# A change to a kernel

A Trainium2 kernel in raw Bass. Each change is traced through the code before it is run; then its result is given, and at the end why.

## The inputs

The reference program's inputs, by name, type and shape:

~~~text
x: float32 [16, 128, 256]
ctx_2048: float32 [16, 128, 256]
mask_BxSx4224_bf0: bool [16, 128, 528]
L0_xattn_wq: float32 [256, 256]
L0_xattn_wk: float32 [256, 256]
L0_xattn_wv: float32 [256, 256]
L0_xattn_wo: float32 [256, 256]
L0_ffn_wa: float32 [256, 16]
L0_ffn_rg: float32 [16, 256, 128]
L0_ffn_rgb: float32 [16, 128]
L0_ffn_rw1: float32 [16, 256, 128]
L0_ffn_rb1: float32 [16, 128]
L0_ffn_rw2: float32 [16, 128, 256]
L0_ffn_rb2: float32 [16, 256]
L0_ffn_sg: float32 [2, 256, 128]
L0_ffn_sgb: float32 [2, 128]
L0_ffn_sw1: float32 [2, 256, 128]
L0_ffn_sb1: float32 [2, 128]
L0_ffn_sw2: float32 [2, 128, 256]
L0_ffn_sb2: float32 [2, 256]
L1_xattn_Wq: float32 [128, 128]
L1_xattn_bq: float32 [128]
L1_xattn_Wk: float32 [32, 128]
L1_xattn_bk: float32 [32]
L1_xattn_Wv: float32 [32, 128]
L1_xattn_bv: float32 [32]
L1_xattn_Wo: float32 [128, 128]
L1_xattn_bo: float32 [128]
L1_ffn_W_up: float32 [1024, 256]
L1_ffn_W_gate: float32 [1024, 256]
L1_ffn_W_down: float32 [256, 1024]
~~~

## The kernel

This version passes the check below. Parts that the changes do not touch are left out, as marked.

~~~python
from contextlib import ExitStack
import numpy as np
import concourse.bass as bass
from concourse import mybir
ALU = mybir.AluOpType
ACT = mybir.ActivationFunctionType
AX = mybir.AxisListType
F32 = mybir.dt.float32
BF16 = mybir.dt.bfloat16
F16 = mybir.dt.float16
U32 = mybir.dt.uint32
I32 = mybir.dt.int32
P = 128
B = 16
D = 256
DB = D // P
GB = 4
NG = B // GB
TOK = GB * P
E = 16
ES = 18
F = 128
DE = 1024
EB = DE // P
H = 16
KV = 4
HD = P // H
T = D
TERMS = 3
ROWS = 48
X_SCALE = 1024.0
SPLIT_TOP = 8192.0
TINY = 1e-12
LN_EPS = 1e-5
QUANT_EPS = 1e-8
THIRDS = 3
ET = ES // THIRDS
CHUNKS = 3 * THIRDS
EW = 6 * D
BLOCKS = 2 * B + E
# ... lines 41 to 47 stand in the diff
LATE = SHARED_FIRST + PAIRS
AHEAD = 2
STARTS = 2 * NG + 3
OWNERS = STARTS + 7
TAILS = OWNERS + 4
QUARTERS = 4
LOADS = [u for u in UNITS if u[0] == "routed" or u[2] == 0]
XT_SLOTS = 6
WS_SLOTS = 4
YO_SLOTS = 3
def load_of(i):
    kind, n, _ = UNITS[i]
    return LOADS.index((kind, n, 0))
LAST_USER = {load_of(i): i for i in range(len(UNITS))}
def rows_in(l):
    return sum((16 if LOADS[k][0] == "shared" else 32) for k in range(l % XT_SLOTS, l + 1, XT_SLOTS))
def stage_of(what, i):
    if i >= LATE:
        return what + "5"
    return "downr" if what == "down" and UNITS[i][0] == "routed" else what
PAIRS_C = GB // 2
SPG = PAIRS_C * KV
DVE_SPLITS = (0, 1, 3)
STEPS = NG * SPG
def pauses(s):
    g, o = divmod(s, SPG)
    return o == SPG - 1 and 1 <= g <= NG - 2 or o == 0 and 2 <= g <= NG - 1
def scores():
    at, t = [], 0
    for s in range(STEPS + 2):
        room = 0 if pauses(s) else STEPS if s > STEPS else min(2, max(0, s - 2 - t))
        at.append(list(range(t, min(t + room, STEPS))))
        t += len(at[-1])
    return at
def front():
    p = [("rows0", 0), ("xt", 0), ("q", 0), ("rows0", 1), ("mags", 0), ("k", 0), ("mags", 1), ("mags", 2), ("s", 0), ("mags", 3)]
    mags = {(0, "v"): (4,), (0, "pt"): (5, 6), (0, "q"): (7, 8)}
    high = {(0, "kv1"): (0,), (1, "pt"): (1,), (1, "k"): (2,), (1, "kv1"): (3,), (2, "pt"): (4,), (2, "k"): (5,), (3, "pt"): (6,),
            (3, "route"): (7,)}
    sent = {(2, "pt"): (0,), (2, "k"): (1, 2), (2, "kv1"): (3,), (3, "pt"): (4,), (3, "at"): (5,), (3, "gates"): (6,),
            (3, "split_keys"): (7,)}
    for g in range(NG):
        later = [("xt", g + 1)] if g + 1 < NG else []
        later += [("v", g), ("pt", g)]
        later += [("q", g + 1)] if g + 1 < NG else []
        later += [("xt2", g - 1)] if g else []
        later += [("at", g)]
        later += [("k", g + 1)] if g + 1 < NG else []
        later += [("scales",)] if g == 0 else []
        later += [("route", g - 1), ("gates", g - 1)] if g else []
        later += [("o", g)]
        later += [("rows0", g + 2)] if g + 2 < NG else []
        later += [("s", g + 1)] if g + 1 < NG else []
        ranked = [("rank", g - 1)] if g else []
        if g + 1 < NG:
            later += [("rows1", g), ("kv1", g), ("split_keys", g)] + ranked
        else:
            later += [("kv1", g)] + ranked + [("ahead", n) for n in range(AHEAD)] + [("rows1", g), ("split_keys", g)]
        later += [("spot", g - 1)] if g else []
        for piece in later:
            p += [piece] + [("mags", n) for n in mags.get((g, piece[0]), ())] + [("high", n) for n in high.get((g, piece[0]), ())]
# ... lines 109 to 124 stand in the diff
    for i in range(len(UNITS)):
        p += [("down", i)]
        if i + 2 < len(UNITS):
            p += [("hidden", i + 2)]
        p += [("evict", i)]
# ... lines 130 to 136 stand in the diff
    side = [[], [], [], []]
    if g == 0 and o in (2, 3):
        for k in range(2):
            side[2 + k] += [("quant", 2, 2 * (o - 2) + k)]
    if g + 1 < NG:
        t = GB * (g + 1)
        if o == 1:
            for n in range(GB):
                side[n] += [("combine", t + n)]
            side[2] += [("rows2", t // 2)]
        if o == 2:
            side[0] += [("rows2", t // 2 + 1)]
        if o == 3:
            side[0] += [("keys", g + 1)]
            side[1] += [("q1", t)]
            side[2] += [("q1r", t)]
            side[3] += [("q1", t + 1)]
        if o == 4:
            side[0] += [("q1r", t + 1)]
            side[1] += [("q1", t + 2)]
            side[2] += [("q1r", t + 2)]
            side[3] += [("q1", t + 3)]
        if o == 5:
            side[0] += [("q1r", t + 3)]
            side[3] += [("gather", 2 * g + 4), ("gather", 2 * g + 5)] if g + 2 < NG else []
    if g:
        n = 2 * (g - 1)
        if o == 0:
            side[3] += [("inv", n)]
        if o == 1:
            side[3] += [("nd", n)]
        if o == 2 and g < NG:
            side[1] += [("o1", n)]
            side[2] += [("o1s", n)]
        if o == 4:
            side[1] += [("inv", n + 1)]
        if o == 5:
            side[1] += [("nd", n + 1)]
        if o == 6:
            side[1] += [("o1", n + 1)]
            side[2] += [("o1s", n + 1)]
            side[3] += [("rows4", g - 1)]
    if pauses(s):
        if o:
            e = EB * (g - 1)
            side[0] += [("xt4", g - 1)]
            side[1] += [("ffn", e)]
            side[2] += [("ffn", e + 1), ("prod", e), ("ffn", e + 2)]
            side[3] += [("prod", e + 1), ("ffn", e + 3), ("prod", e + 2)]
        else:
            e = EB * (g - 2)
            side[0] += [("ffn", e + 4), ("prod", e + 3), ("ffn", e + 5)]
            side[1] += [("prod", e + 4), ("ffn", e + 6), ("prod", e + 5)]
            side[2] += [("ffn", e + 7), ("prod", e + 6), ("prod", e + 7)]
            side[3] += [("down4", 2 * g - 4), ("down4", 2 * g - 3), ("down4s", g - 2)]
    return side
def attention():
    p, flushed, last = [], set(), -1
    for s, steps in enumerate(scores()):
        going, side = s < STEPS, around(s)
        tiles = [(t, k) for t in steps for k in range(4)]
        each = len(tiles) // 4
        for n in range(4):
            if n == 1 and s % 2 == 0 and 0 < s <= STEPS:
                p += [("mt", s // 2 - 1)]
            if going:
                p += [("max", KV * s + n)]
            for t, k in tiles[each * n:each * n + each]:
                behind = t > 0 and t - 1 not in flushed
                if behind and k % 2 == 0:
                    p += [("pv", 2 * (t - 1) + k // 2)]
                p += [("st", 4 * t + k)]
                if behind and k == 2:
                    p += [("take", t - 1)]
                last = t
            if pauses(s) and n < 2 and last not in flushed:
                p += [("pv", 2 * last + n)]
                if n:
                    p += [("take", last)]
                    flushed.add(last)
# ... lines 217 to 233 left out
def tiles_of(piece):
# ... lines 235 to 241 left out
    if what in ("route", "rank", "turned", "total"):
# ... lines 243 to 245 left out
    if what == "blocks":
# ... lines 247 to 249 left out
    if what == "ahead" or what == "hidden" and n >= AHEAD:
        parts = 2 if UNITS[n][0] == "routed" else 1
        return [(stage_of(m, n), n, "st" if n >= LATE else "main", 1, parts) for m in ("gate", "up")]
    if what == "down":
        return [(stage_of("down", n), n, "st" if n >= LATE else "main", 1, 1)]
    if what == "ct":
        return [("ct", n, "main", 1, 1)]
    if what == "tails":
        return [("tails5", n, "st", 1, 2)]
    if what == "wsum":
        return [("wsum5", n, "st", 1, 1)]
    if what == "q1":
        return [("q1", n, "max", 1, 2)]
# ... lines 263 to 279 left out
class Ring:
    def __init__(self):
        self.bank, self.full, self.empty, self.parts, self.after, self.counter = {}, {}, {}, {}, {}, {}
        owner, at, filled, emptied = {}, dict.fromkeys(RINGS, 0), {}, {}
        for piece in PIECES:
            for stage, n, ring, size, parts in tiles_of(piece):
# ... lines 286 to 289 left out
                filled[counter] = filled.get(counter, 0) + 1
                emptied[stage] = emptied.get(stage, 0) + parts
# ... lines 292 to 310 left out
def build(nc, a):
    with ExitStack() as ctx:
# ... lines 313 to 324 left out
        raw = part(wqkvo, 0, 2048)
# ... lines 326 to 345 left out
        wsum, wscale, half, ffn_c = sb("wsum", [P, 3, 2]), sb("wscale", [P, 3]), sb("half", [P, 3, 2]), sb("ffn_c", [P, 4])
        stats = [sb(f"stats{n}", [P, B, 6]) for n in range(2)]
        mv = [sb(f"mv{n}", [P, B, 2]) for n in range(2)]
        var = [sb(f"var{n}", [P, B]) for n in range(2)]
        rstd = [sb(f"rstd{n}", [P, B]) for n in range(2)]
        nmax, rsum, rinv = sb("nmax", [P, B]), sb("rsum", [P, B]), sb("rinv", [P, B])
# ... lines 352 to 355 left out
        topw = sb("topw", [P, B, 2])
        hot = sb("hot", [P, B, 2, E])
        comb = sb("comb", [P, B, ES])
        cnt, cnt_sum = sb("cnt", [P, B, E], BF16), sb("cnt_sum", [P, E])
        cum = sb("cum", [P, NG + 1, E], BF16)
        places = sb("places", [P, B, E])
        spotf, spot = sb("spotf", [P, 2 * GB]), sb("spot", [P, 2 * B], U32)
        moved = sb("moved", [P, E])
        posf, pos = sb("posf", [P, 2 * B]), sb("pos", [P, 2 * B], U32)
        need, blocks_of, blocks_row = sb("need", [E, E]), sb("blocks_of", [E, 1]), sb("blocks_row", [E, E])
        total = sb("total", [E, 1])
# ... lines 367 to 371 left out
        Vs = sb("Vs", [P, B * 2 * KV * (HD + 1) + 32 - HD - 1])
# ... lines 373 to 375 left out
        acc = sb("acc", [P, B, D])
        xrow = sb("xrow", [P, 4096])
        rows = part(xrow, 0, 4096, F16).rearrange("p (b k) -> p b k", b=B)
# ... lines 379 to 397 left out
        XT = [part(RS, 512 * k, 512, F16).rearrange("p (c n) -> p c n", c=4) for k in range(XT_SLOTS)]
# ... lines 399 to 403 left out
        ranks_by_choice = part(RS, 7168, 512).rearrange("p (n e) -> p n e", n=2 * B)
        late_places = part(RS, 7680, 256).rearrange("p (b e) -> p b e", b=B)
# ... lines 406 to 425 left out
        xd = nc.dram_tensor("rows_scratch", [B * P, 2 * D], F16, kind="Internal").ap()
# ... lines 427 to 429 left out
        qd = nc.dram_tensor("q_scratch", [B, TERMS, P, T], BF16, kind="Internal").ap()
        ud = nc.dram_tensor("inv_scratch", [B // 2, KV, KV, 2, T], F32, kind="Internal").ap()
# ... lines 432 to 448 left out
        xt_in = sems("xt_in", XT_SLOTS)
# ... lines 450 to 492 left out
        def _(sp):
# ... lines 494 to 504 left out
                experts = slice(third * ET, (third + 1) * ET)
                w = a[("wg", "wu", "w2")[m]][experts]
                if m == 2:
                    sp.dma_start(W_raw[:, experts, m, :], w.rearrange("e f d -> f e d")).then_inc(w_chunk[c], 16)
                else:
                    for d in range(DB):
                        sp.dma_start(W_raw[:, experts, m, d * F:(d + 1) * F],
                                     w[:, d * P:(d + 1) * P, :].rearrange("e p f -> p e f")).then_inc(w_chunk[c], 16)
            load_x(0)
            for dst, src in ((wq0, "wq0"), (wk0, "wk0")):
                sp.dma_start(dst, a[src].rearrange("(b p) e -> p b e", p=P)).then_inc(w_attn0, 16)
            load_ctxT(0)
            load_x(1)
            for dst, src in ((wv0, "wv0"), (wo0, "wo0")):
                sp.dma_start(dst, a[src].rearrange("(b p) e -> p b e", p=P)).then_inc(w_attn0v, 16)
            load_ctx(0)
            sp.dma_start(gb[:], a["gb"]).then_inc(w_small, 16)
            sp.dma_start(ub[:], a["ub"]).then_inc(w_small, 16)
            load_chunk(6)
            load_ctxT(1)
            for dst, src in ((wk1, "wk1"), (wk1r, "wk1r"), (wv1, "wv1"), (bk1, "bk1"), (rope, "rope")):
                sp.dma_start(dst[:], a[src]).then_inc(w_small, 16)
            sp.dma_start(bv1[:], a["bv1"].broadcast_to([P, KV * HD])).then_inc(w_small, 16)
            load_chunk(7)
            load_ctx(1)
            load_x(2)
            load_chunk(8)
            load_x(3)
            sp.dma_start(wa[:], a["wa"].rearrange("(b p) e -> p b e", p=P)).then_inc(w_small, 16)
            sp.dma_start(b2[:], a["b2"]).then_inc(w_small, 16)
            sp.dma_start(iota_e[:], a["iota"].broadcast_to([P, E])).then_inc(w_small, 16)
            for c in range(3):
                load_chunk(c)
            from_rows = {}
            def load_rows(l):
                kind, n, _ = LOADS[l]
                slot = l % XT_SLOTS
                if l >= XT_SLOTS:
                    last = LAST_USER[l - XT_SLOTS]
                    sp.wait_ge(*full(stage_of("up", last), last))
                if kind == "shared":
                    sp.wait_ge(xd_stored[n // 2], 16)
                    sp.dma_start_transpose(XT[slot], xd[2 * P * n:2 * P * (n + 1), :]).then_inc(xt_in[slot], 16)
                    return
                if n == 0:
                    sp.wait_ge(xs_zeroed, 16)
                    sp.wait_ge(scattered, 16 * 2 * B)
                    sp.wait_ge(*empty("blocks", 0, 2))
                if n % 2 == 0:
                    _, from_rows[n] = nc.values_load_multi_w_load_instructions(
                        from_of[0:1, 2 * n:2 * n + 4], engines=[mybir.EngineType.SP], min_val=0, max_val=E * REGION - P,
                        skip_runtime_bounds_check_because="a block ends in its expert's region and begins there or in the zeros ahead of it; it is 0 where no expert holds it")
                for b in range(2):
                    first = from_rows[n - n % 2][2 * (n % 2) + b]
                    sp.dma_start_transpose(XT[slot][:, :, b * P:(b + 1) * P], xs[bass.ds(first, P), :]).then_inc(xt_in[slot], 16)
            def first_routed_rows():
                for l in range(SHARED_FIRST // 2, SHARED_FIRST // 2 + XT_SLOTS):
                    load_rows(l)
            def load_raw(n):
                if n:
                    sp.wait_ge(tern_done, QUARTERS * n)
                else:
                    sp.wait_ge(*full("o", B // 2 - 1))
                sp.dma_start(raw, a[("wup", "wgate", "wdown")[n]]).then_inc(raw_in, 16)
            def at(g):
                if g + 2 < NG:
                    sp.wait_ge(*full("s", 2 * g + 1))
                    load_ctxT(g + 2)
                if g == 0:
                    for c in range(3, 6):
                        load_chunk(c)
                    for dst, src in ((wq1, "wq1"), (wq1r, "wq1r"), (bq1, "bq1"), (bo1, "bo1")):
                        sp.dma_start(dst[:], a[src]).then_inc(w_queries, 16)
                    for q in range(KV):
                        sp.dma_start(wo1[32 * q:32 * q + 32, :], a["wo1"].rearrange("(r q h) e -> q r h e", r=HD, q=KV)[q])\
                            .then_inc(w_queries, 16)
                if g == 1:
                    sp.wait_ge(zeroed, 4)
                    sp.dma_start(xs.rearrange("(e r) k -> r e k", e=E)[0:P], part(zero, 0, 256, F16).rearrange("p (o k) -> p o k", o=1)
                                 .broadcast_to([P, E, 2 * D])).then_inc(xs_zeroed, 16)
# ... lines 585 to 591 stand in the diff
                    sp.wait_ge(*full("at", 2 * g + 1))
                    load_ctx(g + 2)
                sp.wait_ge(row_lo, g + 1)
                sp.dma_start(xd[TOK * g:TOK * (g + 1), :].rearrange("(n p) k -> p n k", p=P), rows[:, GB * g:GB * g + GB, :])\
                    .then_inc(xd_stored[g], 16)
                sp.wait_ge(k_split, g + 1)
# ... lines 598 to 604 stand in the diff
                if kind == "routed":
                    sp.wait_ge(*empty("downr", i))
                    sp.dma_start(ys[2 * P * n:2 * P * (n + 1), :].rearrange("(b p) k -> p b k", p=P), yo[:, n % YO_SLOTS, :, :])\
                        .then_inc(y_stored[n % YO_SLOTS], 16)
            def keys(g):
                sp.wait_ge(k_stored[g], 16)
                if g >= 2:
                    sp.wait_ge(*full("st", 4 * (SPG * (g - 1) - 1) + 3))
                elif g:
                    sp.wait_ge(k_split, NG)
                else:
                    sp.wait_ge(w_low, 2 * CHUNKS)
                if g:
                    sp.wait_ge(*full("smax", 64 * (g - 1)))
                for i in range(2):
                    if g < 2:
                        at = 64 * i + ROWS
                        sp.dma_start(KS[g][at:at + 2, :, :, :].rearrange("r b h (x k) -> r (b h x) k", k=P),
                                     ones[0:2, :].rearrange("p (o k) -> p o k", o=1).broadcast_to([2, PAIRS_C * KV * T // P, P]))\
                            .then_inc(k_stacked, 16)
                    for r, term in enumerate((0, 0, 0, 1, 1, 2)):
                        sp.dma_start(KS[g % 2][64 * i + 8 * r:64 * i + 8 * r + 8, :, :, :].rearrange("d b h k -> d b (h k)"),
                                     kd[g, term].rearrange("(b i) d h k -> i d b (h k)", i=2)[i]).then_inc(k_stacked, 16)
            def q1(n):
                g, j = divmod(n, GB)
                i, p = j % 2, j // 2
                sp.wait_ge(q_split[i], n // 2 + 1)
                if g >= 2:
                    sp.wait_ge(*full("st", 4 * (SPG * (g - 1) - 1) + 3))
                if g:
                    sp.wait_ge(*full("smax", 64 * (g - 1) + 32 * p))
                if n == 0:
                    for k in range(NG):
                        sp.wait_ge(xd_stored[k], 16)
                if g == 0:
                    for r, term in enumerate((0, 1, 2, 0, 1, 0)):
                        at = 64 * i + HD * r
                        sp.dma_start(QS[0][at:at + HD, p, :, :].rearrange("r h k -> r (h k)"), qsplit[:, j, term, :])\
                            .then_inc(q_stacked[j], 16)
                else:
                    sp.dma_start(qd[n].rearrange("t p k -> p t k"), qsplit[:, j, :, :]).then_inc(q_stored[i], 16)
                    if i:
                        stacked_queries(n - 1)
                        stacked_queries(n)
            def stacked_queries(n):
                g, j = divmod(n, GB)
                i, p = j % 2, j // 2
                sp.wait_ge(q_stored[i], 16 * ((n - GB) // 2 + 1))
                flat = qd[n].rearrange("t (d h) k -> (t d) (h k)", h=H)
                for r0, count in ((0, 3), (3, 2), (5, 1)):
                    at = 64 * i + HD * r0
                    sp.dma_start(QS[g % 2][at:at + HD * count, p, :, :].rearrange("r h k -> r (h k)"), flat[0:HD * count])\
                        .then_inc(q_stacked[j], 16)
            def take(t):
                if t % KV != KV - 1:
                    return
                g, p = divmod(t // KV, PAIRS_C)
                sp.wait_ge(*empty("pv", t))
                for q in range(KV):
                    sp.dma_start(inv[32 * q:32 * q + 32, p, :], U[p][32 * q + HD:32 * q + HD + 1, :, :, :].rearrange("r h i k -> r (h i k)"))\
                        .then_inc(sums_in[p], 16)
                if g:
                    sp.wait_ge(*full("o1", 2 * (g - 1) + p))
                for q in range(KV):
                    sp.dma_start(num[32 * q:32 * q + 32, 2 * p:2 * p + 2, :].rearrange("r i k -> r (i k)"),
                                 U[p][32 * q:32 * q + HD, :, :, :].rearrange("r h i k -> r (h i k)")).then_inc(nd_in[p], 16)
            def inverses(n):
                g, p = divmod(n, PAIRS_C)
                sp.wait_ge(den_inv, n + 1)
                sp.dma_start(ud[n].rearrange("q h i (c k) -> (q h i c) k", k=64), inv[:, p, :]).then_inc(inv_stored, 16)
                sp.wait_ge(inv_stored, 16 * (n + 1))
                if g:
                    sp.wait_ge(normed, 2 * (n - 2) + 2)
                for q in range(KV):
                    sp.dma_start(den[32 * q:32 * q + 32, 2 * p:2 * p + 2, :].rearrange("r i k -> r (i k)"),
                                 ud[n, q].rearrange("(o h) i k -> o h (i k)", o=1).broadcast_to([HD, KV, 2 * T])).then_inc(nd_in[p], 16)
            def down4(g):
                sp.wait_ge(*empty("down4", 2 * g + 1))
                sp.dma_start(a["out"][GB * g:GB * g + GB].rearrange("b s d -> s b d"), acc[:, GB * g:GB * g + GB, :]).then_inc(stored, 16)
            does = dict(at=at, split_keys=split_keys, rowsin=first_routed_rows, raw=load_raw, down=down, evict=evict, keys=keys, q1r=q1, take=take,
# ... lines 685 to 690 left out
        def _(pool):
# ... lines 692 to 762 left out
            def gather(n):
# ... lines 764 to 769 left out
                for t in (2 * n, 2 * n + 1):
                    for k in range(2):
                        pool.indirect_dma_start(yk[:, t % GB, k, :], None, ys, bass.IndirectOffsetOnAxis(pos[:, 2 * t + k:2 * t + k + 1], 0))\
                            .then_inc(y_back[n % 2], 16)
            def rows2(n):
# ... lines 775 to 787 left out
            def q1(n):
                if n not in DVE_SPLITS:
                    pool.wait_ge(*empty("q1", n))
# ... lines 791 to 799 left out
            does = dict(rows0=rows0, rows1=rows1, split_keys=split_keys, scales=scales, high=high, scatter=scatter, gather=gather,
                        rows2=rows2, nd=nd, q1r=q1, rows4=rows4, ffn=ffn)
# ... lines 802 to 807 left out
        def _(act):
# ... lines 809 to 854 left out
            def hidden(i):
# ... lines 856 to 862 left out
                for b in range(RING.parts[gate, i]):
                    at = slice(0, 2 * P) if kind == "shared" else slice(b * P, (b + 1) * P)
                    if kind == "routed" and n == 0:
                        act.wait_ge(*empty("blocks", 0))
# ... lines 867 to 882 left out
            def ct(g):
                act.wait_ge(*full("ct", g))
# ... lines 885 to 890 left out
                act.activation(combT[g % 2], tile("ct", g)[0:ES, :], ACT.Copy, scale=fac[0:ES, 5:6]).then_inc(emptied["ct"], 1)
            def magnitudes(n):
                act.wait_ge(raw_in, 16 * (n + 1))
                act.activation(tern[n][:], raw, ACT.Abs, accum_out=wsum[:, n, 0:1]).then_inc(abs_sums, 1)
# ... lines 895 to 942 left out
            does = dict(xt=xt, q=q, s=s, at=at, rows1=rows1, xt2=xt2, route=route, high=high, hidden=hidden, split=split,
                        evict=evict, ct=ct, abs=magnitudes, st=st, take=take, stack=stack, xt4=xt4, ffn=ffn)
# ... lines 945 to 948 left out
        def _(pe):
# ... lines 950 to 1070 left out
            def turned():
                room("turned", 0)
                pe.wait_ge(scale_step, SCALE_STEPS)
                for n, x in enumerate((gb, ubs)):
                    i = pe.transpose(tile("turned", 0)[0:ES, n * P:(n + 1) * P], x[:], ident[:])
                done(i, "turned")
            def totals():
                room("total", 0)
                done(mm(tile("total", 0)[0:E, 0:1], cum[:, NG, :], ones[:, 0:1]), "total")
# ... lines 1080 to 1084 left out
            def blocks():
                room("blocks", 0)
                pe.wait_ge(sort_step, OWNERS)
                pe.wait_ge(*empty("turned", 0))
                mm(tile("blocks", 0)[0:1, 2 * BLOCKS:3 * BLOCKS], expert_row[:], owner[:])
                mm(tile("blocks", 0)[0:1, 3 * BLOCKS:4 * BLOCKS], ones16[:, 0:1], held[:])
                for n in range(2):
                    i = mm(tile("blocks", 0)[:, n * BLOCKS:(n + 1) * BLOCKS], biasT[0:E, n * P:(n + 1) * P], owner[:])
                done(i, "blocks")
            def tails():
# ... lines 1095 to 1097 left out
            def ahead(i):
                kind, n, e = UNITS[i]
                slot = load_of(i) % XT_SLOTS
# ... lines 1101 to 1124 left out
            def down(i):
# ... lines 1126 to 1130 left out
                if biased:
                    pe.wait_ge(*empty("ct", n // 2))
# ... lines 1133 to 1141 left out
            def ct(g):
                room("ct", g)
# ... lines 1144 to 1146 left out
                for j in range(GB):
                    i = pe.transpose(tile("ct", g)[0:ES, j * P:(j + 1) * P], comb[:, GB * g + j, :], ident[:])
                done(i, "ct")
            def totals_of_weights(n):
                room("wsum5", n)
                pe.wait_ge(abs_sums, n + 1)
                done(mm(tile("wsum5", n)[:, 0:1], ones_f[:], wsum[:, n, 0:1]), "wsum5")
            def q1(n):
                g, j = divmod(n, GB)
                room("q1", n)
# ... lines 1157 to 1159 left out
                for r, w in enumerate((wq1, wq1r)):
                    i = mm(tile("q1", n)[:, r * T:(r + 1) * T], w[:], xn3[:, j, :])
                done(i, "q1")
# ... lines 1163 to 1247 left out
            does = dict(xt=xt, q=q, k=k, s=s, v=v, pt=pt, at=at, o=o, kv1=kv1, xt2=xt2, route=route, rank=rank, turned=turned,
                        total=totals, starts=starts, blocks=blocks, tails=tails, ahead=ahead, hidden=hidden, down=down, ct=ct, wsum=totals_of_weights, q1=q1,
# ... lines 1250 to 1255 left out
        def _(dve):
# ... lines 1257 to 1358 left out
            def kv1(g):
# ... lines 1360 to 1369 left out
                values = Vs[:, 0:B * 2 * KV * (HD + 1)].rearrange("p (n h c) -> p n h c", h=KV, c=HD + 1)
# ... lines 1371 to 1430 left out
            def turned():
                dve.wait_ge(*full("turned", 0))
                dve.wait_ge(base_sum, NG)
                dve.tensor_copy(biasT, tile("turned", 0)[0:ES, 0:2 * P]).then_inc(emptied["turned"], 1)
            def totals():
                dve.wait_ge(*full("total", 0))
                dve.tensor_copy(total[:], tile("total", 0)[0:E, 0:1]).then_inc(emptied["total"], 1)
                dve.wait_ge(*empty("total", 0))
                sort(STARTS - 2, dve.tensor_scalar(need[:], iota_e[0:E, :], float(P), total[:, 0:1], ALU.mult, ALU.is_lt))
                sort(STARTS - 1, dve.tensor_reduce(blocks_of[:], need[:], AX.X, ALU.add))
                dve.tensor_scalar(blocks_row[:], below16[:], blocks_of[:, 0:1], float(P), ALU.mult, ALU.mult).then_inc(sort_step, 1)
            def starts():
# ... lines 1443 to 1452 left out
                sort(STARTS + 6, dve.tensor_scalar(held[:], held[:], total[:, 0:1], lift[:, 0:1], ALU.min, ALU.add))
                dve.tensor_tensor(held[:], held[:], owner[:], ALU.mult).then_inc(sort_step, 1)
            def tails():
# ... lines 1456 to 1458 left out
                sort(OWNERS + 2, dve.scalar_tensor_tensor(out=tail[:, 1:2], in0=blocks_of[:], scalar=float(P), in1=total[:], op0=ALU.mult,
# ... lines 1460 to 1462 left out
            def positions():
# ... lines 1464 to 1466 left out
                thrown, shift = (tile("tails5", 0)[:, E * k:E * (k + 1)].rearrange("p (o e) -> p o e", o=1).broadcast_to([P, B, E])
# ... lines 1468 to 1471 left out
                dve.tensor_tensor(places[:], places[:], moved[:].rearrange("p (o e) -> p o e", o=1).broadcast_to([P, B, E]), ALU.add)\
# ... lines 1473 to 1476 left out
                sort(TAILS + 3, dve.tensor_tensor(ranks_by_choice.rearrange("p (b k) e -> p b k e", k=2), hot[:],
                                                  places[:].rearrange("p b (o e) -> p b o e", o=1).broadcast_to([P, B, 2, E]), ALU.mult))
                sort(TAILS + 4, dve.tensor_reduce(posf[:], ranks_by_choice, AX.X, ALU.add))
                dve.tensor_copy(pos[:], posf[:]).then_inc(placed, 1)
            def blocks():
                dve.wait_ge(*full("blocks", 0))
                dve.tensor_copy(row_of[:], tile("blocks", 0)[0:1, 2 * BLOCKS:3 * BLOCKS]).then_inc(emptied["blocks"], 1)
                dve.tensor_copy(from_of[:], tile("blocks", 0)[0:1, 3 * BLOCKS:4 * BLOCKS]).then_inc(emptied["blocks"], 1)
                dve.tensor_copy(bias_of[:], tile("blocks", 0)[:, 0:2 * BLOCKS]).then_inc(emptied["blocks"], 1)
# ... lines 1486 to 1500 left out
            def copy_weights(n):
                if n % 2 == 0:
                    if n == 0:
                        dve.wait_ge(*empty("blocks", 0, 1))
# ... lines 1505 to 1510 left out
                if n >= WS_SLOTS:
                    dve.wait_ge(*full("downr", SHARED_FIRST + n - WS_SLOTS))
# ... lines 1513 to 1542 left out
            def quant(n, k):
# ... lines 1544 to 1551 left out
                step(dve.tensor_scalar(tpos[:, some], raw[:, some], half[:, n, 0:1], None, ALU.is_gt))
                dve.scalar_tensor_tensor(out=tern[n][:, some], in0=raw[:, some], scalar=half[:, n, 1:2], in1=tpos[:, some], op0=ALU.is_lt,
# ... lines 1554 to 1568 left out
            def combine(t):
# ... lines 1570 to 1584 left out
            def rows2(n):
# ... lines 1586 to 1589 left out
            def q1(n):
                g, j = divmod(n, GB)
                dve.wait_ge(*full("q1", n))
                if n >= 2:
                    dve.wait_ge(q_step[n % 2], 4 * (n // 2) - 3)
                for r in range(2):
                    dve.scalar_tensor_tensor(out=qr[:, r, j % 2, :], in0=tile("q1", n)[:, r * T:(r + 1) * T], scalar=bq1[:, r:r + 1],
                                             in1=rope[:, r, :], op0=ALU.add, op1=ALU.mult).then_inc(emptied["q1"], 1)
                if n in DVE_SPLITS:
                    dve.wait_ge(*empty("q1", n))
# ... lines 1600 to 1657 left out
            does = dict(rows0=rows0, k=k, s=s, v=v, pt=pt, o=o, rows1=rows1, mags=magnitudes, scales=scales, kv1=kv1, gates=gates,
                        spot=spots, turned=turned, total=totals, starts=starts, blocks=blocks, tails=tails, pos=positions, hidden=hidden, split=split,
                        evict=evict, wsum=total_of_weights, quant=quant, combine=combine, rows2=rows2, q1r=q1, max=maxima, mt=mt, inv=inverses, o1s=o1, rows4=rows4,
# ... lines 1661 to 1664 left out
def layouts(i):
# ... lines 1666 to 1668 left out
    turned = np.roll(heads, -(HD // 2), axis=1).T.reshape(-1)
# ... lines 1670 to 1676 left out
    return {
        "x": f(i["x"]), "ctx": f(i["ctx_2048"]),
        "ctxT": f(i["ctx_2048"].transpose(0, 2, 1).reshape(B, DB, P, P)),
# ... lines 1680 to 1685 left out
        "wq1": f(Wq[by_d].T), "wq1r": f(Wq[turned].T), "wk1": f(Wk[k_by_d].T), "wk1r": f(Wk[k_turned].T), "wv1": f(Wv.T),
        "bq1": f(np.stack([bq[by_d], bq[turned]], axis=1)),
# ... lines 1688 to 1693 left out
def kernel(**inputs):
# ... lines 1695 to 1699 left out
    aps["out"] = nc.dram_tensor("out", (B, P, D), F32, kind="ExternalOutput").ap()
# ... lines 1701 to 1703 left out
~~~

## The check

Each version is built for the chip and then run in the instruction-level simulator with its race detector on. The run must end, and the outputs must be finite and agree with the reference within bounds. A version can fail by a data race, a semaphore race, a deadlock, NaN or inf, wrong values, a read of memory that it has not written, or a refusal by the build. The simulator fills memory that was never written with NaN and refuses most reads of bytes that still belong to an earlier tile.

## Change 1, to the kernel above

~~~diff
--- before.py
+++ after.py
@@ -41,7 +41,7 @@
 PAIRS = BLOCKS // 2
 SLOTS = BLOCKS * P
 REGION = (B + 1) * P
-SHARED_FIRST = 10
+SHARED_FIRST = B
 UNITS = [("shared", n // 2, n % 2) for n in range(SHARED_FIRST)]
 UNITS += [("routed", n, 0) for n in range(PAIRS)]
 UNITS += [("shared", n // 2, n % 2) for n in range(SHARED_FIRST, B)]
@@ -109,16 +109,12 @@
             p += [("scatter", t) for t in sent.get((g, piece[0]), ())]
     return p
 def experts():
-    among = {0: [("turned",), ("total",)], 1: [("starts",), ("keys", 0)], 2: [("blocks",), ("rowsin",)], 3: [("ct", 1)], 4: [("abs", 0)], 5: [("wsum", 0)], 6: [("ct", 2), ("tails",)],
-             7: [("pos",)], 18: [("raw", 1)], 20: [("abs", 1), ("ct", 3)], 22: [("wsum", 1)], 30: [("raw", 2)]}
+    among = {0: [("turned",), ("total",)], 1: [("starts",), ("keys", 0)], 2: [("blocks",), ("rowsin",)], 3: [("ct", 1)], 4: [("abs", 0)],
+             5: [("wsum", 0)], 6: [("ct", 2), ("tails",)], 7: [("pos",)], 10: [("ct", 3)], 24: [("raw", 1)], 26: [("abs", 1)],
+             28: [("wsum", 1)], 36: [("raw", 2)]}
     for k in range(QUARTERS):
-        among[12 + 2 * k] = [("quant", 0, k)] + among.get(12 + 2 * k, [])
-        among[24 + 2 * k] = [("quant", 1, k)] + among.get(24 + 2 * k, [])
-    among[LATE - 1] = [("gather", 0), ("abs", 2)]
-    among[LATE] = [("wsum", 2)]
-    among[LATE + 2] = [("combine", 0), ("combine", 1), ("rows2", 0), ("gather", 1)]
-    among[LATE + 3] = [("q1", 0), ("q1", 1), ("q1r", 0), ("q1r", 1)]
-    among[LATE + 4] = [("combine", 2), ("combine", 3), ("rows2", 1)]
+        among[18 + 2 * k] = [("quant", 0, k)] + among.get(18 + 2 * k, [])
+        among[30 + 2 * k] = [("quant", 1, k)] + among.get(30 + 2 * k, [])
     p = [("xt2", 3), ("route", 3), ("gates", 3), ("rank", 3), ("hidden", 0), ("split", 0), ("spot", 3),
          ("hidden", 1), ("split", 1), ("raw", 0), ("scatter", 8), ("high", 8)]
     p += [("scatter", t) for t in range(9, B)] + [("ct", 0)]
@@ -130,7 +126,9 @@
         if i + 2 < len(UNITS):
             p += [("split", i + 2)]
         p += among.get(i, [])
-    p += [("q1", 2), ("q1", 3), ("q1r", 2), ("q1r", 3), ("gather", 2), ("gather", 3)]
+    p += [("gather", 0), ("abs", 2), ("wsum", 2), ("combine", 0), ("combine", 1), ("rows2", 0), ("gather", 1), ("q1", 0), ("q1", 1),
+          ("q1r", 0), ("q1r", 1), ("combine", 2), ("combine", 3), ("rows2", 1), ("q1", 2), ("q1", 3), ("q1r", 2), ("q1r", 3),
+          ("gather", 2), ("gather", 3)]
     return p
 def around(s):
     g, o = divmod(s, SPG)
@@ -585,7 +583,7 @@
             def split_keys(g):
                 if g == NG - 1:
                     sp.wait_ge(*full("at", 2 * g + 1))
-                    for l in range(SHARED_FIRST // 2):
+                    for l in range(XT_SLOTS):
                         load_rows(l)
                 if g + 2 < NG:
                     sp.wait_ge(*full("v1", g))
@@ -598,7 +596,7 @@
                 sp.dma_start(kd[g].rearrange("t b d h k -> (b d h) t k"), ksplit[:, g % 2, :, :]).then_inc(k_stored[g], 16)
             def down(i):
                 for l, user in LAST_USER.items():
-                    if user == i and i >= SHARED_FIRST and l + XT_SLOTS < len(LOADS):
+                    if user == i and (i >= SHARED_FIRST or l + XT_SLOTS < SHARED_FIRST // 2) and l + XT_SLOTS < len(LOADS):
                         load_rows(l + XT_SLOTS)
             def evict(i):
                 kind, n, _ = UNITS[i]
~~~

### Trace

1. Hunks in order.
   - `SHARED_FIRST` goes from 10 to `B` = 16. This alters `UNITS`, `LOADS`, `LAST_USER`, `LATE`, and every slot number derived from them.
   - `experts()`: the `among` table is retimed. ct(3) is at 10, quant 0 at 18 to 24, raw 1 at 24, abs 1 at 26, wsum 1 at 28, quant 1 at 30 to 36, raw 2 at 36. `("rowsin",)` stays at 2. Entries at `LATE` and after are removed.
   - The tail of `experts()`: gather, abs 2, wsum 2, combine, rows2 and q1 now follow the whole unit loop.
   - `split_keys(3)`: loads 0 to 5 instead of 0 to 4. This touches XT slots 0 to 5 and `xt_in[0..5]`.
   - `down(i)` on SP: it may now also issue loads with `l + XT_SLOTS < SHARED_FIRST // 2`.

2. Numbers. `BLOCKS` = 2*16+16 = 48, so PAIRS = 24. Before: 10 shared, 24 routed and 6 shared units, LATE = 34. After: 16 shared (units 0 to 15), 24 routed (16 to 39), none trailing, LATE = 40 = len(UNITS). `LOADS` is 8 shared (0 to 7) then 24 routed (8 to 31). `LAST_USER` is 1, 3, 5, 7, 9, 11, 13, 15 for loads 0 to 7, then 16 for load 8, 17 for load 9, up to 39 for load 31.

3. Does the retimed `among` table break the combine-weight tiles? Shared units need `pe.wait_ge(*empty("ct", n // 2))`, with n now up to 7. ct(0) precedes the loop. ct(1) after unit 3 serves units 4 to 7, ct(2) after 6 serves 8 to 11, and ct(3) after 10 serves 12 to 15. Each is placed before its first consumer's `down`, so this order closes.

4. Are raw and quant in order? raw(0) is before the loop and waits for `full("o", 7)`. quant(0, 0..3) sit at 18, 20, 22, 24, and at 24 the quant entry is placed ahead of raw(1), whose wait is `tern_done >= 4`. abs(1) at 26 follows. quant(1, 0..3) are at 30 to 36, with raw(2) after the last one. abs(2) and wsum(2) come at the tail; the quants of matrix 2 are in attention steps 2 and 3. The order is consistent.

5. Stages ending in "5": `stage_of` returns them only for i >= 40, so gate5, up5 and down5 have no tiles now. `tails5` and `wsum5` remain on ring "st". Whether other lines name the vanished stages is left out.

6. First shared loads. `split_keys(3)` runs `load_rows(0..5)` before `sp.wait_ge(row_lo, g + 1)` and the store that fills `xd_stored[3]`. Could one of them wait for that store? A shared load waits `xd_stored[n // 2]`, with n at most 5, so index at most 2. Those stores were issued in split_keys(0..2). No self-wait arises here.

7. Slot 5 is words 2560 to 3071 of RS. It used to be written first in `rowsin`, behind the scatter and `blocks` waits; now it is written in split_keys(3). What else lived in those bytes at that time stands in left-out lines, so the point stays open.

8. Loads 6 and 7 on SP. In `down(i)`, the condition `l + XT_SLOTS < SHARED_FIRST // 2` is l + 6 < 8, so l = 0 or 1.
   - down(1): user of load 0 is 1, so load 6 (slot 0) is issued.
   - down(3): user of load 1 is 3, so load 7 (slot 1) is issued.
   - From i = 16: load 8's user gives load 14, and so on to 31.
   Each load is issued once in total: 0 to 5, 6, 7, 8 to 13 in `rowsin`, 14 to 31. The count is right; the order remains to be tested.

9. Where is `rowsin`? The loop appends ("down", 2), hidden 4, evict 2, split 4, then `among[2]` = blocks, rowsin. ("down", 3) comes only in the next trip. So SP's stream reads: down(1) with load 6, down(2), `rowsin` with loads 8 to 13, then down(3) with load 7. Sequencer waits on SP block its later instructions, as each engine has its own single instruction stream.

10. Can `rowsin` finish before load 7 is issued? `range(SHARED_FIRST // 2, SHARED_FIRST // 2 + XT_SLOTS)` is 8 to 13. Each has `l >= XT_SLOTS`, so each runs `sp.wait_ge(*full(stage_of("up", last), last))`:
   - l = 8, slot 2: last = LAST_USER[2] = 5.
   - l = 9, slot 3: last = 7.
   - l = 10, slot 4: last = 9.
   - l = 11, slot 5: last = 11.
   - l = 12, slot 0: last = LAST_USER[6] = 13; load 6 has been issued, so this can be met.
   - l = 13, slot 1: last = LAST_USER[7] = 15.
   Unit 15 is ("shared", 7, 1), and `load_of(15)` = 7. Its rows come from load 7, which is behind this wait on the same queue.

11. Could PE complete "up" of unit 15 without load 7? `rows_in(7)` sums loads 1 and 7 of slot 1: 16 + 16 = 32 on `xt_in[1]`. Only load 1's 16 has been issued. The exact PE wait line is left out, but `rows_in` exists to give that count, and unit 14 is the first that needs it (hidden(14) follows down(12)). So PE stops at unit 14, "up" 15 is never filled, and SP never passes l = 13. No other queue issues load 7.

12. Did the older order avoid this? With SHARED_FIRST = 10, `rowsin` covered loads 5 to 10, whose waits reached units 1, 3, 5, 7, 9. Those use loads 0 to 4, all issued in split_keys(3). The cycle is therefore new: SP l = 13 waits for up 15, up 15 waits for load 7, and load 7 waits for SP to leave `rowsin`.

13. The tail: gather(0) and the combines sit after unit 39; execution never reaches them.

14. Weighing. The slot 5 reuse in step 7 is possible but rests on unseen lines. The cycle through `rowsin` and down(3) follows from printed program order on every schedule. The forecast is that the kernel hangs while unit 14 waits for its rows.

Verdict before the run: it deadlocks (chance of passing: 4 in 100).

### Result

The version deadlocked.

~~~text
DeadlockException: Deadlock detected!
simulate(): machine quiescent with 5 timeline(s) still parked — deadlock:
  Core 0: SP waits for PE, PE waits for SP.
  Core 0: SP is stuck at I-10011 (FusedRegOps, just before kernel.py:557): filled_tiles (Sem109) is 137 and must be >= 142. PE I-3919 (Matmult, kernel.py:951) would add 1, but comes 6 instructions after I-3913, where PE is stuck; 78 more instructions would add to it.
  Core 0: PE is stuck at I-3913 (EventSemaphore, just before kernel.py:951): xt_in1 (Sem207) is 16 and must be >= 32. SP I-254 (DmaTransposeAnt, kernel.py:557) would add 16, but comes 1 instruction after I-10011, where SP is stuck; 8 more instructions would add to it.
  Core 0: PL is stuck at I-1188 (EventSemaphore, just before kernel.py:770): y_stored0 (Sem215) is 0 and must be >= 128. SP I-284 (DMACopy, kernel.py:605) would add 16, but comes 11 instructions after I-10011, where SP is stuck; 7 more instructions would add to it.
  Core 0: DVE is stuck at I-8227 (EventSemaphore, just before kernel.py:1496): filled_tiles (Sem109) is 137 and must be >= 139. PE I-3919 (Matmult, kernel.py:951) would add 1, but comes 6 instructions after I-3913, where PE is stuck; 78 more instructions would add to it.
  Core 0: ACT is stuck at I-1893 (EventSemaphore, just before kernel.py:866): filled_tiles (Sem109) is 137 and must be >= 138. PE I-3919 (Matmult, kernel.py:951) would add 1, but comes 6 instructions after I-3913, where PE is stuck; 78 more instructions would add to it.
~~~

## Trying a fix

Step 11 found it: PE's `xt_in1` stands at 16 of 32 because load 7 sits one instruction behind SP's wait for 142 on `filled_tiles`, load 13's wait in `rowsin`. `("rowsin",)` must follow `("down", 3)`; key 3 is its first such place.

~~~diff
--- before.py
+++ after.py
@@ -110,5 +110,5 @@
     return p
 def experts():
-    among = {0: [("turned",), ("total",)], 1: [("starts",), ("keys", 0)], 2: [("blocks",), ("rowsin",)], 3: [("ct", 1)], 4: [("abs", 0)],
+    among = {0: [("turned",), ("total",)], 1: [("starts",), ("keys", 0)], 2: [("blocks",)], 3: [("ct", 1), ("rowsin",)], 4: [("abs", 0)],
              5: [("wsum", 0)], 6: [("ct", 2), ("tails",)], 7: [("pos",)], 10: [("ct", 3)], 24: [("raw", 1)], 26: [("abs", 1)],
              28: [("wsum", 1)], 36: [("raw", 2)]}
~~~

Load 7 is now issued in `down(3)` after `up` of unit 3, so units 14 and 15 get 32 on `xt_in[1]` and load 13 can follow. No printed SP piece from there to `down(16)` is needed earlier. Load counts per slot stay the same. The remaining risk is a hidden fault in routed units or the retimed tail, whose memory sharing is partly left out; likely it holds. Chance of passing: 77 in 100.

The patched version passed the check.

The run confirms that `("rowsin",)` after `("down", 3)` breaks the circular wait and that the retimed pieces run to the end; the patched version was not run on a chip. One detail of the try is wrong: the transpose one instruction behind SP's wait (I-254, on the routed line of `load_rows`) is load 13's own first block. Load 7's transpose comes later, in `down(3)`, and is one of the "8 more instructions" that would add to `xt_in1`. The patch cures the fault. It gives up no part of the change and no printed overlap: load 8 waits for `up` of unit 5 anyway, behind load 7's wait for unit 3. No printed place repeats the slip.

## Why change 1 failed

The rule: on one queue, a wait that frees a slot must not stand ahead of the load that feeds the consumer it waits for. It comes from the code's order of pieces, with the Trainium skill's overview page, which gives each engine its own instruction stream. Before the change, `rowsin` waited only for units fed by loads 0 to 4, issued in `split_keys(3)`. A chip would hang too (not run), since no timing breaks this wait.

The trace in hindsight. The forecast before the run was right. Steps 10 and 11 decided it. Step 13 is false in part: "execution never reaches them" does not hold for `gather(0)`, since Pool is parked on `y_stored0` at that gather's wait, needing 128 (8 stores of 16 in slot 0). The combines are indeed not reached.

Step 7 left the slot 5 bytes open on left-out lines. The patched version keeps that earlier write, so the simulator accepts it there; the chip is not settled by that. Step 11 took the PE wait from `rows_in` without its line, and the message confirms it. Step 5's doubt about vanished stages is closed by the patched version, which was built and passed.

To carry over. When a change alters how many loads share a ring of slots, or moves their issue points, list each queue's loads in issue order and check that every slot-free wait names a consumer whose own load is issued earlier on that queue, or on another queue that does not itself depend on that wait.
